# A change to a kernel

A Trainium2 kernel in raw Bass. Each change is traced through the code before it is run; then its result is given, and at the end why.

## The inputs

The reference program's inputs, by name, type and shape:

~~~text
x: float32 [8, 128, 128]
ctx_1024: float32 [8, 77, 128]
mask_Bx1xSxS2_bk1: bool [8, 1, 128, 77]
L0_xattn_Wq: float32 [128, 128]
L0_xattn_bq: float32 [128]
L0_xattn_Wk: float32 [128, 128]
L0_xattn_bk: float32 [128]
L0_xattn_Wv: float32 [128, 128]
L0_xattn_bv: float32 [128]
L0_xattn_Wo: float32 [128, 128]
L0_xattn_bo: float32 [128]
L0_ffn_Wg: float32 [8, 128]
L0_ffn_W1: float32 [8, 512, 128]
L0_ffn_b1: float32 [8, 512]
L0_ffn_Wo: float32 [128, 256]
L0_ffn_bo: float32 [128]
L1_xattn_ln_gamma: float32 [128]
L1_xattn_ln_beta: float32 [128]
L1_xattn_w_q: float32 [128, 1024]
L1_xattn_w_kv: float32 [128, 2048]
L1_xattn_w_out: float32 [1024, 128]
L1_xattn_b_out: float32 [128]
L1_xattn_gate: float32 [1]
L1_ffn_router_w: float32 [128, 16]
L1_ffn_gate_w: float32 [16, 128, 64]
L1_ffn_up_w: float32 [16, 128, 64]
L1_ffn_down_w: float32 [16, 64, 128]
L1_ffn_shared_gate_w: float32 [128, 128]
L1_ffn_shared_up_w: float32 [128, 128]
L1_ffn_shared_down_w: float32 [128, 128]
~~~

## The kernel

This version passes the check below. Parts that the changes do not touch are left out, as marked.

~~~python
from contextlib import ExitStack
import concourse.bass as bass
from concourse import mybir
B, S, D, K, H = 8, 128, 128, 77, 16
HK = H * K
KC = (HK + 127) // 128
KLAST = HK - 128 * (KC - 1)
HD = D // H
OW = HD + 1
NK = B * K
NKH = NK // 2
E0, F0 = 8, 256
EP = 4
E1, F1, FS = 16, 64, 128
EI = E1 * F1
IC = (EI + FS) // 128
HEADS = [(0, 5), (5, 10), (10, 16)]
CHUNKS = [(0, 4), (4, 8), (8, 10)]
PT_BANKS = (3, 4, 7)
START_A, START_B, START_C, START_D = 0, B + .5, 2 * B + 1, 3 * B + 2.5
ICHUNKS = [(0, 4), (4, 8), (8, 9)]
WIDE = 2 * EI + 2 * FS + E1
WPIECE = WIDE // B
EPS, EPS_TOP = 1e-5, 1e-9
MASKED = -1e15
BIG = 3.0e38
def rows_of(c):
    return 128 if c < KC - 1 else KLAST
class Tile:
    def __init__(self, n, odd):
        self.n, self.odd = n, odd
    def back(self, k):
        return Tile(self.n - k, (self.odd + k) % 2)
    def pairs(self, per):
        return (self.n - self.odd) * (per // 2)
    def live(self):
        return not isinstance(self.n, int) or 0 <= self.n < B
def steps(eng, lag, step):
    first = max(2, lag + lag % 2)
    for n in range(first):
        step(Tile(n, n % 2))
    with eng.Fori(0, (B - first) // 2) as i:
        for odd in range(2):
            step(Tile(i * 2 + (first + odd), odd))
    for n in range(B, B + lag):
        step(Tile(n, n % 2))
class Phase:
    def __init__(self, start, ahead, lag, step, before=None):
        self.start, self.ahead, self.lag, self.step, self.before = start, ahead, lag, step, before
        self.first = max(2, lag + lag % 2)
    def slot(self, n):
        return self.start + n - self.ahead
    def part(self, numbers):
        for n in numbers:
            for at in self.step(Tile(n, n % 2)):
                yield self.slot(n) + at
    def loop(self, eng):
        with eng.Fori(0, (B - self.first) // 2) as i:
            for odd in range(2):
                for _ in self.step(Tile(i * 2 + (self.first + odd), odd)):
                    pass
def beside(tail, head):
    a, b = next(tail, None), next(head, None)
    while a is not None or b is not None:
        if b is None or (a is not None and a <= b):
            a = next(tail, None)
        else:
            b = next(head, None)
def joined(eng, phases):
    tail, end = iter(()), 0
    for phase in phases:
        while phase.slot(phase.first) < end:
            phase.first += 2
        if phase.before:
            phase.before()
        beside(tail, phase.part(range(phase.first)))
        phase.loop(eng)
        tail, end = phase.part(range(B, B + phase.lag)), phase.slot(B + phase.lag)
    beside(tail, iter(()))
def wait(eng, sem, value):
    if not isinstance(value, int) or value > 0:
        eng.wait_ge(sem, value)
class Chain:
    def __init__(self, eng, sem, per):
        self.eng, self.sem, self.per = eng, sem, per
    def made(self, ins):
        ins.then_inc(self.sem, 1)
    def need(self, t, k):
        self.eng.wait_ge(self.sem, t.n * self.per + k)
def build(nc, x, ctx_t, mask, w0, cols, rows, w1, b1, wg, wo0, wq, wk, wv, wout, gate, gu, rsh, down,
          ident, hmask, vmask, out):
    f32, f32r, bf16, u8 = mybir.dt.float32, mybir.dt.float32r, mybir.dt.bfloat16, mybir.dt.uint8
    ALU, ACT, AX = mybir.AluOpType, mybir.ActivationFunctionType, mybir.AxisListType
    vw_dram = nc.dram_tensor("vw_scratch", [B, HK, D], f32, kind="Internal").ap()
    with ExitStack() as stack:
        def sb(name, shape, dt=f32, on=stack):
            return on.enter_context(nc.sbuf_tensor(name, shape, dt))
        def sem(name):
            return stack.enter_context(nc.semaphore(name))
        bank = [stack.enter_context(nc.psum_tensor(f"bank{i}", [128, 512], f32)) for i in range(8)]
# ... lines 101 to 125 left out
        var, scale = sb("var", [128, 2]), sb("scale", [128, 2])
# ... lines 127 to 172 left out
            ub = sb("ub", [128, E0, F0], on=phase_b)
            gb = sb("gb", [128, 2, F0], on=phase_b)
            part = sb("part", [128, EP, F0], on=phase_b)
        tg = sb("tg", [128, 3, 512])
# ... lines 177 to 183 left out
        def loaded(eng, *which):
            for n in which:
                eng.wait_ge(load[n], 16)
# ... lines 187 to 204 left out
        b_lg, b_lg_done, b_h, b_tanh, b_u, b_acc = (
            sem("b_lg"), sem("b_lg_done"), sem("b_h"), sem("b_tanh"), sem("b_u"), sem("b_acc"))
        b_neg, b_exp, b_comb = sem("b_neg"), sem("b_exp"), sem("b_comb")
        b_part, b_sum = sem("b_part"), sem("b_sum")
# ... lines 209 to 223 left out
        d_sh, d_gu, d_tanh, d_tanh_sh, d_z, d_sh_done, d_mul = (
            sem("d_sh"), sem("d_gu"), sem("d_tanh"), sem("d_tanh_sh"), sem("d_z"), sem("d_sh_done"), sem("d_mul"))
        d_neg, d_exp, d_comb = sem("d_neg"), sem("d_exp"), sem("d_comb")
# ... lines 227 to 229 left out
        G_K, G_V, G_WQ, G_A, G_M, G_XT, G_Q, G_WG, G_B = 0, 2, 4, 6, 10, 14, 16, 18, 19
        N_B = 2 * H
        N_FIRST = G_B + N_B
        def columns(tensor, t, width):
            return tensor[:, bass.ds(t.n * width, width)]
        def tile_of(tensor, t):
            if isinstance(t.n, int):
                return tensor[:, t.n, :]
            return tensor[:, bass.ds(t.n, 1), :].rearrange("p o d -> p (o d)")
# ... lines 239 to 248 left out
            def store(t):
                sp.wait_ge(vw_act, t.n * 2 + 2)
                sp.wait_ge(vw_dve, t.n * 2 + 2)
                dst = vw_dram[bass.ds(t.n, 1), :, :].rearrange("o (h k) d -> k (o h) d", h=H)
                sp.dma_start(dst, vws[:, t.odd, :, :].rearrange("k a (h d) -> k (a h) d", h=4)).then_inc(vw_stored[t.odd], 16)
# ... lines 254 to 261 left out
            def fetch(t):
                wait(sp, c_y, t.n - 1)
                src = vw_dram[bass.ds(t.n, 1), :, :]
                sp.dma_start(vw[:, t.odd, 0:KC - 1, :],
                             src[:, 0:128 * (KC - 1), :].rearrange("o (c p) d -> p (o c) d", p=128)
                             ).then_inc(c_vw[t.odd], 16)
                sp.dma_start(vw[0:KLAST, t.odd, KC - 1, :],
                             src[:, 128 * (KC - 1):HK, :].rearrange("o p d -> p (o d)")
                             ).then_inc(c_vw[t.odd], 16)
            steps(sp, 0, fetch)
            def result(t):
                sp.wait_ge(d_y_done, t.n + 1)
                sp.dma_start(out[bass.ds(t.n, 1), :, :].rearrange("o s d -> s (o d)"),
                             yb[:, t.odd, :]).then_inc(d_out[t.odd], 16)
# ... lines 276 to 279 left out
        def _(pool):
            ps = nc.gpsimd
            own = [0]
            def link(ins):
                own[0] += 1
                ins.then_inc(pool_first, 1)
                pool.wait_ge(pool_first, own[0])
# ... lines 287 to 289 left out
            def inverse_root(t, var_sem, scale_sem):
                pool.wait_ge(var_sem, t.n + 1)
                u = slice(t.odd, t.odd + 1)
                ps.tensor_tensor(scale[:, u], var[:, u], root[:, 0:1], ALU.pow).then_inc(scale_sem, 1)
# ... lines 294 to 305 left out
            def context(t):
                wait(pool, vw_ready, (t.n - 1) * 4)
                ps.tensor_copy(cb_hi[:, t.odd, :], columns(ctx_hi, t, K))
                ps.tensor_copy(cb_lo[:, t.odd, :], columns(ctx_lo, t, K)).then_inc(cb_done, 1)
                wait(pool, w1t_ready, t.n - 1)
                rows4 = w1_s[:, bass.ds(t.n * 4, 4), :]
                ps.tensor_tensor(w1f[:, t.odd, :, 0:D - 1], rows4[:, :, 0:D - 1],
                                 rows4[:, :, D - 1:D].broadcast_to([128, 4, D - 1]), ALU.subtract)
                ps.tensor_copy(w1f[:, t.odd, :, D - 1], b1_s[:, bass.ds(t.n * 4, 4)]).then_inc(w1_done, 1)
# ... lines 315 to 338 left out
            def step_b(t):
# ... lines 340 to 343 left out
                if t.live():
                    pool.wait_ge(b_u, t.n * E0 + EP)
                    pool.wait_ge(b_comb, t.n + 1)
                    ps.tensor_tensor(part[:, :, :], ub[:, 0:EP, :],
# ... lines 348 to 354 left out
            def before_b():
                pool.wait_ge(tanh_done, 1)
                ps.memset(one[0:1, :], 1.0)
                ps.tensor_scalar(rows_s[:, 2, :], rows_s[:, 2, :], tanh_g[:, 0:1], None, ALU.mult).then_inc(c_bias0, 1)
            def before_c():
                loaded(pool, "gu", "rsh")
# ... lines 361 to 381 left out
            def weigh(t, half):
                pool.wait_ge(d_z, t.n * 2 + half + 1)
                pool.wait_ge(d_comb, t.n + 1)
                if half == 0:
                    wait(pool, d_it6, t.n - 1)
                    wait(pool, d_it5, (t.n - 1) * 2)
                ps.tensor_tensor(
                    inter[:, t.odd, half * 512:(half + 1) * 512].rearrange("p (e f) -> p e f", f=F1),
                    z2[:, half, :].rearrange("p (e f) -> p e f", f=F1),
                    comb[:, t.odd, half * 8:half * 8 + 8].unsqueeze(2).broadcast_to([128, 8, F1]),
                    ALU.mult).then_inc(d_mul, 1)
            def step_d(t):
                yield 0.3
                if t.back(1).live():
                    weigh(t.back(1), 1)
                yield 0.7
                if t.live():
                    weigh(t, 0)
# ... lines 400 to 402 left out
        def _(act):
# ... lines 404 to 409 left out
            def group(g):
                act.wait_ge(first_ready[g % 8], g // 8 + 1)
                return bank[g % 8]
            loaded(act, "ctx")
            ac.activation(ctx_hi[:, :], ctx_s[:, :], ACT.Copy).then_inc(ctx_split, 1)
            loaded(act, "cols")
            for i in range(2):
# ... lines 417 to 423 left out
            loaded(act, "ident")
            ac.activation(idb[:, :], id_s[:, 0, :], ACT.Copy).then_inc(consts_done, 1)
            loaded(act, "gate", "wout")
            ac.activation(tanh_g[:, :], gate_s[:, :], ACT.Tanh).then_inc(tanh_done, 1)
            act.wait_ge(tanh_done, 1)
            act.wait_ge(bd_zero, 2)
            for h in range(2):
                half = slice(64 * h, 64 * h + 64)
                ac.activation(pair_o[half, :, h, :], wout_s[half, :, :], ACT.Copy,
                              scale=tanh_g[half, 0:1]).then_inc(outw_done, 1)
            def wq_group(i):
                g = G_WQ + i
                src = group(g)[:, :].rearrange("p (c d) -> p c d", c=4)
                for h in range(2):
                    half = slice(64 * h, 64 * h + 64)
                    last = ac.activation(pair_q[half, 4 * i:4 * i + 4, h, :], src[half, :, :], ACT.Copy)
                last.then_inc(first_done[g % 8], 1)
            for i in range(2):
                wq_group(i)
            for g0, hi in ((G_A, a_hi), (G_M, m_hi)):
                for i in range(4):
                    ac.activation(hi[:, i * 512:(i + 1) * 512], group(g0 + i)[:, :], ACT.Copy).then_inc(hi_done, 1)
            for i in range(2):
                g = G_XT + i
                ac.activation(xn_t[:, i * 512:(i + 1) * 512], group(g)[:, :], ACT.Copy).then_inc(first_done[g % 8], 1)
            for i in range(2):
                g = G_Q + i
                ac.activation(q_t[:, i * 512:(i + 1) * 512], group(g)[:, :], ACT.Identity,
                              bias=cols_s[:, 0:1]).then_inc(first_done[g % 8], 1)
            g = G_WG
            ac.activation(wgt[:, :], group(g)[:, 0:E0], ACT.Copy).then_inc(first_done[g % 8], 1)
            for i in range(0, N_B, 2):
                g = G_B + i
                ac.activation(b_all[:, 0:4, (i // 2) * K:(i // 2) * K + K],
                              group(g)[:, 0:NKH].rearrange("p (b k) -> p b k", k=K),
                              ACT.Copy).then_inc(first_done[g % 8], 1)
            def step_w(t):
                wait(act, vw_stored[t.odd], t.pairs(16))
                for c in (0, 2):
                    act.wait_ge(vw_ready, t.n * 4 + c + 1)
                    ac.activation(vws[:, t.odd, c, :], bank[c][0:K, :], ACT.Copy).then_inc(vw_act, 1)
                act.wait_ge(w1t_ready, t.n + 1)
                ac.activation(w1_hi[:, bass.ds(t.n, 1), :].rearrange("p o f -> p (o f)"), bank[4 + t.odd][:, :],
                              ACT.Copy).then_inc(w1t_hi, 1)
            act.wait_ge(first_ready[(N_FIRST - 1) % 8], (N_FIRST - 1) // 8 + 1)
            steps(act, 0, step_w)
            for stored in vw_stored:
                act.wait_ge(stored, 16 * (B // 2))
            def probs_a(q, c):
                c0, c1 = CHUNKS[c]
                if c == 0:
                    wait(act, a_ready[6], q.n - 1)
                b = 3 if c != 1 else 4
                act.wait_ge(a_ready[b], q.n * 2 + c // 2 + 1 if b == 3 else q.n + 1)
                src = bank[b][:, 0:(c1 - c0) * 128].rearrange("p (c q) -> p c q", q=128)
                if c < 2:
                    ins = ac.activation(pt[:, q.odd, c0:c1, :], src, ACT.Copy)
                else:
                    ac.activation(pt[:, q.odd, c0:c0 + 1, :], src[:, 0:1, :], ACT.Copy)
                    ins = ac.activation(pt[0:KLAST, q.odd, c0 + 1, :], src[0:KLAST, 1, :], ACT.Copy)
                ins.then_inc(a_done[b], 1)
            def exp_a(t, g):
                h0, h1 = HEADS[g]
                act.wait_ge(a_sub, t.n * 3 + g + 1)
                cut = p[:, t.odd, h0 * K:h1 * K]
                ac.activation(cut, cut, ACT.Exp, scale=HD ** -0.5).then_inc(a_exp, 1)
            def step_a(t):
# ... lines 491 to 493 left out
                if q3.live():
                    act.wait_ge(a_ready[7], q3.n * 3 + 3)
                    ac.activation(columns(xn_t, q3, S), bank[7][:, 256:384], ACT.Copy).then_inc(a_done[7], 1)
                yield 0.2
                if q2.live():
                    act.wait_ge(a_ready[7], q2.n * 3 + 1)
                    ac.activation(ot[:, q2.odd, 0:128], bank[7][:, 0:128], ACT.Copy).then_inc(a_done[7], 1)
                yield 0.3
                if t.live():
# ... lines 503 to 518 left out
            def router_exp(t, n, neg_sem, exp_sem):
                act.wait_ge(neg_sem, t.n + 1)
                ac.activation(ee[:, t.odd, 0:n], lg[:, 0:n], ACT.Exp, bias=neg[:, t.odd:t.odd + 1],
                              accum_out=ssum[:, t.odd:t.odd + 1]).then_inc(exp_sem, 1)
            def halves(t, there, n, used, m, hi_sem):
                act.wait_ge(there, n)
                wait(act, used, m)
                ac.activation(lhs_hi[:, t.odd, :], columns(xn_t, t, S), ACT.Copy).then_inc(hi_sem, 1)
            def tanh_b(t, e):
                act.wait_ge(b_h, t.n * E0 + e + 1)
                ac.activation(th[:, e % 4, :], bank[e % 4][:, F0:2 * F0], ACT.Tanh, scale=0.5).then_inc(b_tanh, 1)
            def step_b(ahead):
# ... lines 531 to 541 left out
                if q2.live():
                    act.wait_ge(b_gt, q2.n + 1)
                    ac.activation(ot[:, q2.odd, :], bank[5][:, 0:256], ACT.Copy).then_inc(b_gt_done, 1)
                yield .35
                if t.live():
                    router_exp(t, E0, b_neg, b_exp)
                if ahead.live():
                    halves(ahead, a_done[7], ahead.n * 3 + 3, b_h, (ahead.n - 1) * E0, b_prep_hi)
                yield .45
                if t.live():
                    tanh_b(t, 2)
                yield .55
                if t.live():
                    tanh_b(t, 3)
                    ac.activation(columns(wide_hi, t, WPIECE), columns(wide_s, t, WPIECE), ACT.Copy).then_inc(wide_act, 1)
                yield .65
                if t.live():
# ... lines 559 to 562 left out
                if q3.live():
                    act.wait_ge(b_xt, q3.n + 1)
                    ac.activation(columns(xn_t, q3, S), bank[7][:, 0:128], ACT.Copy).then_inc(b_xt_done, 1)
            def before_b():
                loaded(act, "gu", "rsh")
            def probs_c(q, c):
# ... lines 569 to 574 left out
                if c < 2:
                    ins = ac.activation(pt[:, q.odd, c0:c1, :], src, ACT.Copy)
                else:
                    ac.activation(pt[:, q.odd, c0:c0 + 1, :], src[:, 0:1, :], ACT.Copy)
                    ins = ac.activation(pt[0:KLAST, q.odd, c0 + 1, :], src[0:KLAST, 1, :], ACT.Copy)
                ins.then_inc(c_pt_done[c], 1)
            def exp_c(t, g):
                h0, h1 = HEADS[g]
                act.wait_ge(c_sub, t.n * 3 + g + 1)
                cut = p[:, t.odd, h0 * K:h1 * K]
                ac.activation(cut, cut, ACT.Exp, scale=64 ** -0.5).then_inc(c_exp, 1)
            def step_c(t):
# ... lines 587 to 595 left out
                if q2.live():
                    probs_c(q2, 2)
                yield 0.6
                if t.live():
                    exp_c(t, 1)
                    exp_c(t, 2)
                yield 0.97
                if q3.live():
                    act.wait_ge(c_xt, q3.n + 1)
                    ac.activation(columns(xn_t, q3, S), bank[6][:, 0:128], ACT.Copy).then_inc(c_xt_done, 1)
            def tanh_d(t, h):
                act.wait_ge(d_gu, t.n * 2 + h + 1)
                ac.activation(tg[:, h, :], bank[2 * h][:, :], ACT.Tanh, scale=0.5).then_inc(d_tanh, 1)
            def step_d(ahead):
                t, q = ahead.back(1), ahead.back(2)
                yield 0
                if q.live():
                    tanh_d(q, 1)
                    act.wait_ge(d_it5, q.n * 2 + 1)
                    ac.activation(it[:, q.odd, 0:4, :], bank[5][:, :].rearrange("p (c q) -> p c q", q=128),
                                  ACT.Copy).then_inc(d_it5_done, 1)
                yield 0.2
                if t.live():
                    router_exp(t, E1, d_neg, d_exp)
                    ac.activation(tg[:, 2, 0:FS], bank[4][:, 0:FS], ACT.Tanh, scale=0.5).then_inc(d_tanh_sh, 1)
                    tanh_d(t, 0)
                yield 0.5
                if ahead.live():
                    halves(ahead, c_xt_done, ahead.n + 1, d_gu, (ahead.n - 1) * 2, d_prep_hi)
                yield 0.6
                if q.live():
                    act.wait_ge(d_it6, q.n + 1)
                    ac.activation(it[:, q.odd, 4:8, :], bank[6][:, :].rearrange("p (c q) -> p c q", q=128),
                                  ACT.Copy).then_inc(d_it6_done, 1)
                    act.wait_ge(d_it5, q.n * 2 + 2)
                    ac.activation(it[:, q.odd, 8, :], bank[5][:, 0:128], ACT.Copy).then_inc(d_it5_done, 1)
            joined(act, [Phase(START_A, 0, 3, step_a), Phase(START_B, 1, 4, step_b, before_b),
                         Phase(START_C, 0, 3, step_c), Phase(START_D, 1, 2, step_d)])
        @block.vector
        def _(dve):
            ve = nc.vector
            own = [0]
            def link(ins):
                own[0] += 1
                ins.then_inc(dve_first, 1)
                dve.wait_ge(dve_first, own[0])
            def group(g):
                dve.wait_ge(first_ready[g % 8], g // 8 + 1)
                return bank[g % 8]
            def row_stats(chain, t):
                chain.made(ve.bn_stats(out=st[:, t.odd, :], in_=tile_of(xr, t)))
            def row_mean(chain, t):
                chain.made(ve.bn_aggr(out=ag[:, t.odd, :], in_=st[:, t.odd, :]))
            def row_var(chain, t, var_sem, twice=False):
                u = t.odd
                chain.need(t, 2)
                ve.tensor_scalar(var[:, u:u + 1], ag[:, u, 1:2], 1.0 + EPS if twice else 1.0,
                                 EPS * EPS if twice else EPS, ALU.mult, ALU.add).then_inc(var_sem, 1)
            def normed(row, t, scale_sem, xh_sem, last=None):
                u = t.odd
                dve.wait_ge(scale_sem, t.n + 1)
                n = D if last is None else D - 1
                if last is not None:
                    ve.memset(xh[:, u, D - 1:D], last)
                ve.tensor_scalar(xh[:, u, 0:n], row[:, 0:n], ag[:, u, 0:1], scale[:, u:u + 1],
                                 ALU.subtract, ALU.mult).then_inc(xh_sem, 1)
# ... lines 662 to 693 left out
            def step_w(t):
                wait(dve, vw_stored[t.odd], t.pairs(16))
                for c in (1, 3):
                    dve.wait_ge(vw_ready, t.n * 4 + c + 1)
                    ve.tensor_copy(vws[:, t.odd, c, :], bank[c][0:K, :]).then_inc(vw_dve, 1)
                dve.wait_ge(w1t_hi, t.n + 1)
                e = bass.ds(t.n, 1)
                ve.tensor_tensor(w1_lo[:, e, :].rearrange("p o f -> p (o f)"), bank[4 + t.odd][:, :],
                                 w1_hi[:, e, :].rearrange("p o f -> p (o f)").bitcast(f32),
                                 ALU.subtract).then_inc(w1t_done, 1)
# ... lines 704 to 712 left out
            def maximum(t, g, scores):
                h0, h1 = HEADS[g]
                dve.wait_ge(scores, t.n * 3 + g + 1)
                ve.tensor_reduce(mx[:, t.odd, h0:h1], bank[g][:, 0:(h1 - h0) * K].rearrange("p (h k) -> p h k", k=K),
                                 AX.X, ALU.max).then_inc(scores_max, 1)
            def minus_max(t, g, first, sub):
                h0, h1 = HEADS[g]
                dve.wait_ge(scores_max, (first + t.n) * 3 + g + 1)
                ve.tensor_tensor(p[:, t.odd, h0 * K:h1 * K].rearrange("p (h k) -> p h k", k=K),
                                 bank[g][:, 0:(h1 - h0) * K].rearrange("p (h k) -> p h k", k=K),
                                 mx[:, t.odd, h0:h1].unsqueeze(2).broadcast_to([128, h1 - h0, K]),
                                 ALU.subtract).then_inc(sub, 1)
            chain_o, chain_ya = Chain(dve, a_chain, 1), Chain(dve, a_chain_y, 2)
            def values(t, c):
# ... lines 727 to 733 left out
                if c < 2:
                    ins = ve.tensor_tensor(dst, src, msk, ALU.mult)
                else:
                    ve.tensor_tensor(dst[:, 0], src[:, 0], msk[:, 0], ALU.mult)
                    ins = ve.tensor_tensor(dst[0:KLAST, 1], src[0:KLAST, 1], msk[0:KLAST, 1], ALU.mult)
# ... lines 739 to 794 left out
            def largest(chain, t, n):
                chain.made(ve.max(out=top[:, :], in_=lg[:, 0:n]))
            def mark_top(chain, t, neg_sem):
                chain.need(t, 2)
                ve.tensor_scalar(neg[:, t.odd:t.odd + 1], top[:, 0:1], -1.0, None, ALU.mult).then_inc(neg_sem, 1)
                chain.made(ve.tensor_copy(mark[:, 0:2], top[:, 0:2]))
            def without_top(chain, t, n):
                chain.made(ve.match_replace(out=lr[:, 0:n + 6], in_to_replace=mark[:, :],
                                            in_values=lg[:, 0:n + 6], imm_value=-BIG))
            def select(t, n, logits_done):
                ve.tensor_tensor(sel[:, 0:n], lr[:, 0:n], lg[:, 0:n], ALU.is_lt).then_inc(logits_done, 1)
            def selected(chain, t, n, logits_done, exp_sem):
                dve.wait_ge(logits_done, t.n + 1)
                dve.wait_ge(exp_sem, t.n + 1)
                chain.made(ve.tensor_tensor(es[:, 0:n], ee[:, t.odd, 0:n], sel[:, 0:n], ALU.mult))
            chain_rb, chain_yb = Chain(dve, b_chain, 10), Chain(dve, b_chain_y, 2)
            def low_half(t, hi_sem, done_sem):
                dve.wait_ge(hi_sem, t.n + 1)
                ve.tensor_tensor(lhs_lo[:, t.odd, :], columns(xn_t, t, S), lhs_hi[:, t.odd, :].bitcast(f32),
                                 ALU.subtract).then_inc(done_sem, 1)
            def gated(t, e):
                dve.wait_ge(b_tanh, t.n * E0 + e + 1)
                if e < EP:
                    wait(dve, b_part, (t.n - 1) * 2 + 1)
                ve.scalar_tensor_tensor(out=ub[:, e, :], in0=th[:, e % 4, :], scalar=1.0,
                                        in1=bank[e % 4][:, 0:F0], op0=ALU.add, op1=ALU.mult).then_inc(b_u, 1)
            def add_expert(q, k):
                if k == 0:
                    dve.wait_ge(b_acc, q.n + 1)
                    dve.wait_ge(b_u, q.n * E0 + E0)
                wait(dve, b_sum, q.n * (E0 - EP) + k)
                ve.scalar_tensor_tensor(out=gb[:, q.odd, :], in0=ub[:, EP + k, :],
                                        scalar=comb[:, q.odd, EP + k:EP + k + 1], in1=gb[:, q.odd, :],
                                        op0=ALU.mult, op1=ALU.add).then_inc(b_sum, 1)
            def step_b(ahead):
                t, q1, q2, q3 = ahead.back(1), ahead.back(2), ahead.back(3), ahead.back(4)
                yield 0
                if q1.live():
                    gated(q1, 6)
                if q3.live():
                    dve.wait_ge(b_y_done, q3.n + 1)
                if q1.live():
                    gated(q1, 7)
                if q3.live():
                    row_stats(chain_yb, q3)
                yield .15
                if t.live():
                    dve.wait_ge(b_lg, t.n + 1)
                    chain_rb.made(ve.tensor_copy(lg[:, 0:E0], bank[4][:, 0:E0]))
                if q3.live():
                    chain_yb.need(q3, 1)
                yield .2
                if t.live():
                    chain_rb.need(t, 1)
                    gated(t, 0)
                    largest(chain_rb, t, E0)
                if q3.live():
                    row_mean(chain_yb, q3)
                if q1.live():
                    add_expert(q1, 0)
                yield .3
                if t.live():
                    mark_top(chain_rb, t, b_neg)
                if q3.live():
                    row_var(chain_yb, q3, b_var, True)
                if t.live():
                    chain_rb.need(t, 3)
                    gated(t, 1)
                    without_top(chain_rb, t, E0)
                if q1.live():
                    add_expert(q1, 1)
                yield .45
                if t.live():
                    chain_rb.need(t, 4)
                    select(t, E0, b_lg_done)
                    gated(t, 2)
                    selected(chain_rb, t, E0, b_lg_done, b_exp)
                if q1.live():
                    add_expert(q1, 2)
                if q3.live():
                    normed(tile_of(xr, q3), q3, b_scale, b_xh, 1.0)
                yield .6
                if t.live():
                    chain_rb.need(t, 5)
                    chain_rb.made(ve.tensor_reduce(s2[:, 0:1], es[:, 0:E0], AX.X, ALU.add))
                    gated(t, 3)
                    chain_rb.need(t, 6)
                    chain_rb.made(ve.scalar_tensor_tensor(out=s2[:, 1:2], in0=ssum[:, t.odd:t.odd + 1],
                                                          scalar=EPS_TOP, in1=s2[:, 0:1],
                                                          op0=ALU.mult, op1=ALU.add))
                if q1.live():
                    add_expert(q1, 3)
                yield .75
                if t.live():
                    chain_rb.need(t, 7)
                    chain_rb.made(ve.reciprocal(s2[:, 2:3], s2[:, 1:2]))
                if ahead.live():
                    low_half(ahead, b_prep_hi, b_prep)
                if t.live():
                    chain_rb.need(t, 8)
                    ve.tensor_scalar(comb[:, t.odd, 0:E0], es[:, 0:E0], s2[:, 2:3], 0.5,
                                     ALU.mult, ALU.mult).then_inc(b_comb, 1)
                    chain_rb.made(ve.tensor_tensor(csum[:, t.odd:t.odd + 1], s2[:, 0:1], s2[:, 2:3], ALU.mult))
                    gated(t, 4)
                    chain_rb.need(t, 9)
                    row = tile_of(xr, t)
                    chain_rb.made(ve.scalar_tensor_tensor(out=row, in0=rows_s[:, 1, :],
                                                          scalar=csum[:, t.odd:t.odd + 1], in1=row,
                                                          op0=ALU.mult, op1=ALU.add))
                yield .9
                if q2.live():
                    dve.wait_ge(b_y, q2.n + 1)
                    chain_rb.need(q2, 10)
                    row = tile_of(xr, q2)
                    ve.tensor_tensor(row, bank[6][:, 0:D], row, ALU.add).then_inc(b_y_done, 1)
                if t.live():
                    gated(t, 5)
            chain_yc = Chain(dve, c_chain_y, 2)
            def row_sum(t, g):
                h0, h1 = HEADS[g]
                dve.wait_ge(c_exp, t.n * 3 + g + 1)
                ins = ve.tensor_reduce(rs[:, t.odd, h0:h1],
                                       p[:, t.odd, h0 * K:h1 * K].rearrange("p (h k) -> p h k", k=K),
                                       AX.X, ALU.add)
                if g == len(HEADS) - 1:
                    ins.then_inc(c_chain, 1)
            def step_c(t):
                q1, q = t.back(1), t.back(3)
                yield 0
                if q1.live():
                    for g in range(len(HEADS)):
                        row_sum(q1, g)
                yield .15
                if q.live():
                    dve.wait_ge(c_y, q.n + 1)
                    row = tile_of(xr, q)
# ... lines 931 to 969 left out
            def before_d():
                link(ve.memset(lg[:, E1:24], BIG))
            def gate(t, h):
                dve.wait_ge(d_tanh, t.n * 2 + h + 1)
                ve.scalar_tensor_tensor(out=z1[:, h, :], in0=tg[:, h, :], scalar=1.0, in1=bank[2 * h][:, :],
                                        op0=ALU.add, op1=ALU.mult).then_inc(d_z1, 1)
            def gate_times_up(t, h):
                dve.wait_ge(d_z1, t.n * 2 + h + 1)
                wait(dve, d_mul, (t.n - 1) * 2 + h + 1)
                ve.tensor_tensor(z2[:, h, :], z1[:, h, :], bank[2 * h + 1][:, :], ALU.mult).then_inc(d_z, 1)
            def step_d(ahead):
# ... lines 981 to 996 left out
                if q.live():
                    gate_times_up(q, 1)
                yield 0.4
                if t.live():
# ... lines 1001 to 1004 left out
                    chain_rd.made(ve.scalar_tensor_tensor(out=z1[:, 2, 0:FS], in0=tg[:, 2, 0:FS], scalar=1.0,
                                                         in1=bank[4][:, 0:FS], op0=ALU.add, op1=ALU.mult))
                    without_top(chain_rd, t, E1)
                    wait(dve, d_it5, (t.n - 1) * 2)
                    chain_rd.need(t, 4)
                    ve.scalar_tensor_tensor(out=inter[:, t.odd, EI:EI + FS], in0=z1[:, 2, 0:FS], scalar=0.5,
                                            in1=bank[4][:, FS:2 * FS], op0=ALU.mult,
                                            op1=ALU.mult).then_inc(d_sh_done, 1)
                    chain_rd.need(t, 5)
                    select(t, E1, d_lg_done)
                    gate(t, 0)
                    selected(chain_rd, t, E1, d_lg_done, d_exp)
                    chain_rd.made(ve.reciprocal(s2[:, 2:3], ssum[:, t.odd:t.odd + 1]))
                yield 0.75
                if ahead.live():
                    low_half(ahead, d_prep_hi, d_prep)
                yield 0.8
                if t.live():
                    gate_times_up(t, 0)
                    chain_rd.need(t, 7)
                    wait(dve, d_mul, (t.n - 1) * 2)
                    ve.tensor_scalar(comb[:, t.odd, :], es[:, :], s2[:, 2:3], 0.5,
                                     ALU.mult, ALU.mult).then_inc(d_comb, 1)
            joined(dve, [Phase(START_A, 0, 3, step_a), Phase(START_B, 1, 4, step_b),
                         Phase(START_C, 0, 3, step_c), Phase(START_D, 1, 3, step_d, before_d)])
        @block.tensor
        def _(pe):
            te = nc.tensor
            def mm3(dst, a_hi_, a_lo_, b_hi_, b_lo_):
                te.matmul(dst, a_hi_, b_hi_, start=True, stop=False)
                te.matmul(dst, a_hi_, b_lo_, start=False, stop=False)
                return te.matmul(dst, a_lo_, b_hi_, start=False, stop=True)
            def group(g):
                if g >= 8:
                    pe.wait_ge(first_done[g % 8], g // 8)
                return bank[g % 8]
            def ready(ins, g):
                ins.then_inc(first_ready[g % 8], 1)
            loaded(pe, "ctx", "w0")
            for g0, w in ((G_K, 1), (G_V, 2)):
                for i in range(2):
                    ready(te.matmul(group(g0 + i)[:, 0:NKH], w0_s[:, w, :], ctx_s[:, i * NKH:(i + 1) * NKH],
# ... lines 1047 to 1083 left out
            pe.wait_ge(wg_done, 1)
            ready(te.transpose(group(G_WG)[:, 0:E0], wg_s[:, :], id_s[0:E0, 0, 0:E0]), G_WG)
            pe.wait_ge(ctx_split, 2)
            for i in range(4):
# ... lines 1088 to 1097 left out
            def step_w(t):
                pe.wait_ge(cb_done, t.n + 1)
                for c in range(4):
                    wait(pe, vw_act if c % 2 == 0 else vw_dve, (t.n - 1) * 2 + c // 2 + 1)
                    cut = slice(c * 512, (c + 1) * 512)
                    mm3(bank[c][0:K, :], cb_hi[:, t.odd, :], cb_lo[:, t.odd, :], m_hi[:, cut],
# ... lines 1104 to 1111 left out
            for i in range(0, 4):
                pe.wait_ge(vw_act if i % 2 == 0 else vw_dve, B * 2)
            pe.wait_ge(w1t_done, B)
            pe.wait_ge(consts_done, 2)
            pe.wait_ge(ones_done, 2)
            def taken(t, sem, value):
                if isinstance(t.n, int) and t.n == 0:
                    pe.wait_ge(sem, value)
            def scores_a(t, g):
                h0, h1 = HEADS[g]
                dst = bank[g][:, 0:(h1 - h0) * K]
                wait(pe, a_sub, (t.n - 1) * 3 + g + 1)
                te.matmul(dst, lhs[:, t.odd, :], kbd[:, t.odd, h0 * K:h1 * K], start=True, stop=False)
                te.matmul(dst.rearrange("p (h k) -> p h k", k=K), idb[:, :],
                          maskneg[:, bass.ds(t.n, 1), :].broadcast_to([128, h1 - h0, K]),
                          start=False, stop=True).then_inc(a_scores, 1)
            def probs(q, c, b, ready, done, n):
                c0, c1 = CHUNKS[c]
                wait(pe, done, n)
                for j in range(c0, c1):
                    m = rows_of(j)
                    last = te.transpose(bank[b][0:m, (j - c0) * 128:(j - c0 + 1) * 128],
                                        p[:, q.odd, j * 128:j * 128 + m], id_s[:, 0, :])
                last.then_inc(ready, 1)
            def values_a(t, c):
                c0, c1 = CHUNKS[c]
                wait(pe, a_done[5], t.n * 3 + c)
                flat = vper[:, t.odd, :, :].rearrange("p a k -> p (a k)")
                for j in range(c0, c1):
                    m, at = rows_of(j), (j * 128) % K
                    last = te.transpose(bank[5][0:m, (j - c0) * 128:(j - c0 + 1) * 128],
                                        flat[:, at:at + m], id_s[:, 0, :])
                last.then_inc(a_ready[5], 1)
# ... lines 1145 to 1198 left out
            def before_b():
                pe.wait_ge(first_done[G_WG % 8], G_WG // 8 + 1)
                loaded(pe, "wo0")
            def experts(t, e0, e1):
                for e in range(e0, e1):
                    if e < 3:
                        taken(t, a_sub, (B - 1) * 3 + e + 1)
                    elif e == 3:
                        taken(t, a_done[3], B * 2)
                    wait(pe, b_u, t.n * E0 + e - 3)
                    mm3(bank[e % 4][:, :], lhs_hi[:, t.odd, :], lhs_lo[:, t.odd, :], w1_hi[:, e, :],
                        w1_lo[:, e, :]).then_inc(b_h, 1)
            def step_b(t):
                q2, q3 = t.back(2), t.back(3)
                yield .05
                if t.live():
                    pe.wait_ge(b_prep, t.n + 1)
                    taken(t, a_done[4], B)
                    wait(pe, b_lg_done, t.n)
                    te.matmul(bank[4][:, 0:E0], lhs_hi[:, t.odd, :].bitcast(f32), wgt[:, :], start=True, stop=False)
                    te.matmul(bank[4][:, 0:E0], lhs_lo[:, t.odd, :].bitcast(f32), wgt[:, :], start=False,
                              stop=True).then_inc(b_lg, 1)
                    experts(t, 0, 1)
# ... lines 1222 to 1224 left out
                if q2.live():
                    pe.wait_ge(b_sum, (q2.n + 1) * (E0 - EP))
                    wait(pe, b_gt_done, q2.n)
                    taken(q2, a_done[5], B * 3)
# ... lines 1229 to 1260 left out
                if t.live():
                    experts(t, 7, E0)
            def before_c():
                pe.wait_ge(c_bias0, 1)
            def step_c(t):
                q2, q3 = t.back(2), t.back(3)
                for g, (h0, h1) in enumerate(HEADS):
                    yield .1 * g
                    if t.live():
                        if g == 0:
                            pe.wait_ge(c_prep, t.n + 1)
                        wait(pe, c_sub, (t.n - 1) * 3 + g + 1)
                        taken(t, b_u, (B - 1) * E0 + 5 + g)
                        te.matmul(bank[g][:, 0:(h1 - h0) * K], lhs[:, t.odd, :],
                                  b_all[:, bass.ds(t.n, 1), h0 * K:h1 * K].rearrange("p o k -> p (o k)"),
                                  start=True, stop=True).then_inc(c_scores, 1)
                for c in range(len(CHUNKS)):
                    yield .3 + .08 * c
                    if q2.live():
                        if c == 0:
                            pe.wait_ge(c_norm, q2.n + 1)
                            taken(q2, b_u, B * E0)
                            taken(q2, b_lg_done, B)
                        if c == 2:
# ... lines 1285 to 1307 left out
            def before_d():
                pe.wait_ge(wide_done, B)
                loaded(pe, "down")
            def wide(t, dst, at, n):
                return mm3(dst, lhs_hi[:, t.odd, :], lhs_lo[:, t.odd, :], wide_hi[:, at:at + n], wide_lo[:, at:at + n])
            def step_d(t):
                q = t.back(1)
                def inner(c, b, ready, done, n):
                    c0, c1 = ICHUNKS[c]
                    wait(pe, done, n)
                    for j in range(c0, c1):
                        last = te.transpose(bank[b][:, (j - c0) * 128:(j - c0 + 1) * 128],
                                            inter[:, q.odd, j * 128:(j + 1) * 128], id_s[:, 0, :])
                    last.then_inc(ready, 1)
                def gate_up(h, up):
                    if not up:
                        wait(pe, d_z, (t.n - 1) * 2 + h + 1)
                    last = wide(t, bank[2 * h + up][:, :], up * EI + h * 512, 512)
                    if up:
                        last.then_inc(d_gu, 1)
                yield 0
                if t.live():
                    pe.wait_ge(d_prep, t.n + 1)
                    taken(t, c_sub, B * 3)
                    taken(t, c_pt_done[0], B)
                    taken(t, c_pt_done[1], B)
                    wait(pe, d_lg_done, t.n)
                    wait(pe, d_sh_done, t.n)
                    wide(t, bank[4][:, 0:2 * FS + E1], 2 * EI, 2 * FS + E1).then_inc(d_sh, 1)
                yield 0.1
                if q.live():
                    pe.wait_ge(d_mul, q.n * 2 + 1)
                    taken(q, c_y_done, B)
                    inner(0, 5, d_it5, d_it5_done, q.n * 2)
                yield 0.15
                if t.live():
                    gate_up(0, 0)
                    gate_up(0, 1)
                    gate_up(1, 0)
                yield 0.5
                if q.live():
                    pe.wait_ge(d_mul, q.n * 2 + 2)
                    taken(q, c_xt_done, B)
                    pe.wait_ge(d_sh_done, q.n + 1)
                    inner(1, 6, d_it6, d_it6_done, q.n)
                    inner(2, 5, d_it5, d_it5_done, q.n * 2 + 1)
                yield 0.6
                if t.live():
                    gate_up(1, 1)
                yield 0.8
                if q.live():
                    pe.wait_ge(d_it5_done, q.n * 2 + 2)
                    pe.wait_ge(d_it6_done, q.n + 1)
                    wait(pe, d_y_done, q.n)
                    taken(q, c_pt_done[2], B)
                    for j in range(IC):
                        last = te.matmul(bank[7][:, 0:D], it[:, q.odd, j, :], down_s[:, j, :],
                                         start=(j == 0), stop=(j == IC - 1))
                    last.then_inc(d_y, 1)
            joined(pe, [Phase(START_A, 0, 3, step_a), Phase(START_B, 0, 3, step_b, before_b),
                        Phase(START_C, 0, 3, step_c, before_c), Phase(START_D, 0, 1, step_d, before_d)])
def kernel(x, ctx_1024, mask_Bx1xSxS2_bk1, L0_xattn_Wq, L0_xattn_bq, L0_xattn_Wk, L0_xattn_bk, L0_xattn_Wv,
# ... lines 1370 to 1409 left out
    for name, a in arrays.items():
        a = np.ascontiguousarray(a)
        feeds[name + "_in"] = a
        args[name] = nc.dram_tensor(name + "_in", a.shape, mybir.dt.from_np(a.dtype), kind="ExternalInput").ap()
    args["out"] = nc.dram_tensor("out_0", (B, S, D), mybir.dt.float32, kind="ExternalOutput").ap()
# ... lines 1415 to 1417 left out
~~~

## The check

Each version is built for the chip and then run in the instruction-level simulator with its race detector on. The run must end, and the outputs must be finite and agree with the reference within bounds. A version can fail by a data race, a semaphore race, a deadlock, NaN or inf, wrong values, a read of memory that it has not written, or a refusal by the build. The simulator fills memory that was never written with NaN and refuses most reads of bytes that still belong to an earlier tile.

## Change 1, to the kernel above

~~~diff
--- before.py
+++ after.py
@@ -611,14 +611,16 @@
                 yield 0
                 if q.live():
                     tanh_d(q, 1)
+                yield 0.2
+                if t.live():
+                    router_exp(t, E1, d_neg, d_exp)
+                    ac.activation(tg[:, 2, 0:FS], bank[4][:, 0:FS], ACT.Tanh, scale=0.5).then_inc(d_tanh_sh, 1)
+                    tanh_d(t, 0)
+                yield .4
+                if q.live():
                     act.wait_ge(d_it5, q.n * 2 + 1)
                     ac.activation(it[:, q.odd, 0:4, :], bank[5][:, :].rearrange("p (c q) -> p c q", q=128),
                                   ACT.Copy).then_inc(d_it5_done, 1)
-                yield 0.2
-                if t.live():
-                    router_exp(t, E1, d_neg, d_exp)
-                    ac.activation(tg[:, 2, 0:FS], bank[4][:, 0:FS], ACT.Tanh, scale=0.5).then_inc(d_tanh_sh, 1)
-                    tanh_d(t, 0)
                 yield 0.5
                 if ahead.live():
                     halves(ahead, c_xt_done, ahead.n + 1, d_gu, (ahead.n - 1) * 2, d_prep_hi)
@@ -816,6 +818,8 @@
                 dve.wait_ge(b_tanh, t.n * E0 + e + 1)
                 if e < EP:
                     wait(dve, b_part, (t.n - 1) * 2 + 1)
+                else:
+                    wait(dve, b_sum, (t.n - 1) * (E0 - EP) + e - EP + 1)
                 ve.scalar_tensor_tensor(out=ub[:, e, :], in0=th[:, e % 4, :], scalar=1.0,
                                         in1=bank[e % 4][:, 0:F0], op0=ALU.add, op1=ALU.mult).then_inc(b_u, 1)
             def add_expert(q, k):
@@ -850,8 +854,6 @@
                     largest(chain_rb, t, E0)
                 if q3.live():
                     row_mean(chain_yb, q3)
-                if q1.live():
-                    add_expert(q1, 0)
                 yield .3
                 if t.live():
                     mark_top(chain_rb, t, b_neg)
@@ -861,16 +863,12 @@
                     chain_rb.need(t, 3)
                     gated(t, 1)
                     without_top(chain_rb, t, E0)
-                if q1.live():
-                    add_expert(q1, 1)
                 yield .45
                 if t.live():
                     chain_rb.need(t, 4)
                     select(t, E0, b_lg_done)
                     gated(t, 2)
                     selected(chain_rb, t, E0, b_lg_done, b_exp)
-                if q1.live():
-                    add_expert(q1, 2)
                 if q3.live():
                     normed(tile_of(xr, q3), q3, b_scale, b_xh, 1.0)
                 yield .6
@@ -882,25 +880,30 @@
                     chain_rb.made(ve.scalar_tensor_tensor(out=s2[:, 1:2], in0=ssum[:, t.odd:t.odd + 1],
                                                           scalar=EPS_TOP, in1=s2[:, 0:1],
                                                           op0=ALU.mult, op1=ALU.add))
-                if q1.live():
-                    add_expert(q1, 3)
                 yield .75
                 if t.live():
                     chain_rb.need(t, 7)
                     chain_rb.made(ve.reciprocal(s2[:, 2:3], s2[:, 1:2]))
                 if ahead.live():
                     low_half(ahead, b_prep_hi, b_prep)
+                if q1.live():
+                    add_expert(q1, 0)
                 if t.live():
                     chain_rb.need(t, 8)
                     ve.tensor_scalar(comb[:, t.odd, 0:E0], es[:, 0:E0], s2[:, 2:3], 0.5,
                                      ALU.mult, ALU.mult).then_inc(b_comb, 1)
                     chain_rb.made(ve.tensor_tensor(csum[:, t.odd:t.odd + 1], s2[:, 0:1], s2[:, 2:3], ALU.mult))
                     gated(t, 4)
+                if q1.live():
+                    add_expert(q1, 1)
+                if t.live():
                     chain_rb.need(t, 9)
                     row = tile_of(xr, t)
                     chain_rb.made(ve.scalar_tensor_tensor(out=row, in0=rows_s[:, 1, :],
                                                           scalar=csum[:, t.odd:t.odd + 1], in1=row,
                                                           op0=ALU.mult, op1=ALU.add))
+                if q1.live():
+                    add_expert(q1, 2)
                 yield .9
                 if q2.live():
                     dve.wait_ge(b_y, q2.n + 1)
@@ -909,6 +912,8 @@
                     ve.tensor_tensor(row, bank[6][:, 0:D], row, ALU.add).then_inc(b_y_done, 1)
                 if t.live():
                     gated(t, 5)
+                if q1.live():
+                    add_expert(q1, 3)
             chain_yc = Chain(dve, c_chain_y, 2)
             def row_sum(t, g):
                 h0, h1 = HEADS[g]
@@ -1020,11 +1025,11 @@
                     low_half(ahead, d_prep_hi, d_prep)
                 yield 0.8
                 if t.live():
-                    gate_times_up(t, 0)
                     chain_rd.need(t, 7)
                     wait(dve, d_mul, (t.n - 1) * 2)
                     ve.tensor_scalar(comb[:, t.odd, :], es[:, :], s2[:, 2:3], 0.5,
                                      ALU.mult, ALU.mult).then_inc(d_comb, 1)
+                    gate_times_up(t, 0)
             joined(dve, [Phase(START_A, 0, 3, step_a), Phase(START_B, 1, 4, step_b),
                          Phase(START_C, 0, 3, step_c), Phase(START_D, 1, 3, step_d, before_d)])
         @block.tensor
@@ -1334,15 +1339,17 @@
                     wait(pe, d_lg_done, t.n)
                     wait(pe, d_sh_done, t.n)
                     wide(t, bank[4][:, 0:2 * FS + E1], 2 * EI, 2 * FS + E1).then_inc(d_sh, 1)
-                yield 0.1
+                yield 0.15
+                if t.live():
+                    gate_up(0, 0)
+                    gate_up(0, 1)
+                yield .35
                 if q.live():
                     pe.wait_ge(d_mul, q.n * 2 + 1)
                     taken(q, c_y_done, B)
                     inner(0, 5, d_it5, d_it5_done, q.n * 2)
-                yield 0.15
-                if t.live():
-                    gate_up(0, 0)
-                    gate_up(0, 1)
+                yield .4
+                if t.live():
                     gate_up(1, 0)
                 yield 0.5
                 if q.live():
~~~

### Trace

1. Hunks in order.
- ACT `step_d`: the `bank[5]`→`it[:, q.odd, 0:4]` copy (wait `d_it5`, inc `d_it5_done`) moves behind `router_exp`, the `tg[:, 2]` tanh and `tanh_d(t, 0)`.
- DVE `gated`: new `b_sum` wait for `e >= EP`, touching `ub`.
- DVE `step_b`, five hunks: `add_expert(q1, 0..3)` move late; order becomes add0, `comb` write, `gated(t, 4)`, add1, add2, `gated(t, 5)`, add3 (`ub`, `gb`, `comb`, `b_sum`).
- DVE `step_d`: `gate_times_up(t, 0)` moves behind the `comb` write (`d_comb`, `d_z`).
- PE `step_d`: `gate_up(0, 0)`, `gate_up(0, 1)` (banks 0, 1) move ahead of `inner(0, 5, ...)`; `gate_up(1, 0)` follows it.

2. New wait, with `E0 - EP = 4`. `add_expert(q, k)` brings `b_sum` to 4q+k+1. `gated(t, e)` needs 4(t-1)+e-3. Can it wait on an increment issued later on the DVE?
- `gated(t, 4)`: 4(t-1)+1, from add0 of q1 = t-1, issued earlier in the step.
- `gated(t, 5)`: 4(t-1)+2, from add1, earlier.
- `gated(q1, 6)`, `gated(q1, 7)`: 4(q1-1)+3 and +4, from add2, add3 of the previous step.
- t=0: values -3 to 0, integers, skipped by `wait`. t=1: 1, 2, then 3, 4. t=4: 13 to 16. t=7: 25, 26, 27, 28; final `b_sum` 32.
- The loop: `first = max(2, 4)` = 4, so t = ahead-1 ≥ 3 and q1 ≥ 2; the smallest register value is 4·1+3 = 7, positive.
Each wait names exactly the add that reads `ub[:, EP + k]` before the overwrite, so the write-after-read is closed.

3. Read side of `ub`. add0 keeps `dve.wait_ge(b_u, q.n * E0 + E0)`; that count comes from `gated(q1, 7)` at the head of the step. The adds chain on `gb` through `wait(dve, b_sum, q.n * 4 + k)`. `comb[:, q.odd]` of q1 is the other parity from the `comb[:, t.odd]` write between add0 and add1; that write overwrites the slot read by tile t-2's adds, and add0 has already waited for `b_sum` = 4(t-1), all four of them.

4. Can `b_acc` close a cycle? add0 needs `b_acc >= q1+1` and now comes later. Before it sit `gated(t, 0..3)`, whose `ub` write waits on `b_part >= 2(t-1)+1`; previously `gated(t, 1..3)` followed add0. Pool's `part` product for t-1 needs `b_u` and `b_comb` from the previous step only. The rest of Pool's `step_b` is left out.

5. Does the late `b_sum` block PE? PE step n waits `b_sum >= (q2.n + 1) * 4` with q2 = n-2, produced at the end of DVE's step with t = n-1. That step needs `b_tanh`/`b_h` for experts 0 to 5 of n-1, `b_y` for tile n-3 (PE step n-1), and `low_half(n)`, which needs ACT `halves` with `b_h >= (n-1)·8`. Nothing comes from PE step n. At the tail, add3 of tile 7 falls in step ahead=9, inside lag 4.

6. PE `step_d`, banks 0 and 1. `gate_up(0, 0)` keeps `wait(pe, d_z, (t.n - 1) * 2 + 1)`, which covers `gate_times_up(t-1, 0)`, itself behind `d_z1` and `d_tanh`. For t=0 the banks are released by `taken(t, c_sub, B * 3)` at yield 0, still earlier. `gate_up(1, 0)` waits `d_z >= 2t`; for t=0 banks 2 rest on the same `c_sub`. `d_gu` increments keep their order, h=0 then h=1.

7. Cycle among ACT, PE, DVE, Pool in phase D, t = n, q = n-1. ACT `tanh_d(n, 0)` needs `d_gu >= 2n+1`, now issued by PE before `inner(0)`. ACT's copy then needs `d_it5 >= 2q+1` from `inner(0)`, which needs `d_mul >= 2q+1` (Pool `weigh(q, 0)`: `d_z` 2q+1, `d_comb` q+1, both from DVE's previous step) and `d_it5_done >= 2q` from ACT's previous step. `router_exp(n)` needs `d_neg` from the DVE, after `gate_times_up(q, 1)`, which needs `tanh_d(q, 1)`, still first on ACT. The DVE line `wait(dve, d_it5, (t.n - 1) * 2)` refers to tile t-2's `inner(2)`. `inner(2)` needs `d_it5_done` 2q+1, from the moved copy, whose own wait is only for `inner(0)`. For n=1: `d_mul` 1, `d_it5` 1, `d_it5_done` 1. No edge points backwards; DVE lines 981 to 996 and 1001 to 1004 are left out.

8. `it[:, q.odd, 0:4]` is overwritten after `d_it5`, attached to a transpose issued after tile q-2's down matmuls; matmuls complete in program order per the Trainium skill's PSUM page. Bank 5 alternates writer and reader through `d_it5`/`d_it5_done` unchanged.

9. DVE `step_d` swap. The `comb` write waits `d_mul >= 2(t-1)`, `weigh(t-2, 1)`, the last reader of that parity; this never depended on `gate_times_up(t, 0)`. `chain_rd.need(t, 7)` covers `es` and `s2`. `weigh(t, 0)` waits on both semaphores, in either order.

10. Seams. The moved yields stay increasing. PE's D head at 26.65, 26.85+1 sits among C's tail, and `taken(q, c_y_done, B)` is reached later than before. DVE's B tail adds slip later within their slots, against C's head; `taken(t, b_u, ...)` is unaffected, but whether `ub`/`gb` of `phase_b` alias phase C buffers is in left-out lines.

11. No fault follows from the printed lines. The riskiest new access is `gated(t, 4)` writing `ub[:, 4]` right after add0 reads it, closed by `wait(dve, b_sum, (t.n - 1) * (E0 - EP) + e - EP + 1)`. The remaining exposure lies at the unseen seams. The forecast is a pass.

Verdict before the run: it passes the check (chance of passing: 77 in 100).

### Result

The version passed the check.

## Why change 1 passed

A near version failed with a data race:

~~~text
RaceCondition: Single-core race (core 0)
WRITE(ub) without proper synchronization with prior op READ(ub) which is DVE instruction #264, but this WRITE is only synchronized with DVE instructions through #262.
Prior Instruction I-2104 : DVE TensorScalarPtr wait:S[b_u]>=8 out=[dt.float32@gb_set:[[512, 128], [1, 256]]] in=[dt.float32@ub_set+1024:[[2048, 128], [1, 256]], dt.float32@comb_set+4:[[32, 128], [1, 1]], dt.float32@gb_set:[[512, 128], [1, 256]]] op0=AluOpType.mult reverse0=False op1=AluOpType.add reverse1=False apply_transpose=False is_tensor_scalar_addr=False is_scalar_tensor_tensor=True is_tensor_tensor_scan=False negate_second_output=False  update:S[b_sum]++1
[cut]
~~~

From that version to this one:

~~~diff
--- before.py
+++ after.py
@@ -819,4 +819,6 @@
                 if e < EP:
                     wait(dve, b_part, (t.n - 1) * 2 + 1)
+                else:
+                    wait(dve, b_sum, (t.n - 1) * (E0 - EP) + e - EP + 1)
                 ve.scalar_tensor_tensor(out=ub[:, e, :], in0=th[:, e % 4, :], scalar=1.0,
                                         in1=bank[e % 4][:, 0:F0], op0=ALU.add, op1=ALU.mult).then_inc(b_u, 1)
~~~

The exposed place is `ub[:, EP + k, :]` on the DVE. With the adds moved late, `add_expert(q1, 0)` reads `ub[:, 4, :]` only three instructions ahead of `gated(t, 4)`, which overwrites it.

The near version's message names that reader, I-2104. `ub_set+1024` is 4·256, slot 4; `comb_set+4` is parity 0, column 4; `b_u>=8` is tile 0. The writer is cut from the message; the only printed write of `ub[:, 4, :]` is `gated(t, 4)`, and the next one after this read is tile 1's. By the message, the write is synchronized only through #262 while the read is #264. That fits `chain_rb.need(t, 8)`, which names the `reciprocal` issued before `low_half` and the add.

The deciding rule comes from the message: for the race detector, order on the DVE's queue does not order a write after a read; a wait or an explicit drain must. The added wait gives (1-1)·4+4-4+1 = 1, exactly I-2104's `b_sum` increment. For tile 1, e = 5, 6, 7 give 2, 3, 4, each the add that reads that slot.

In the original kernel all four adds stood before the `reciprocal`, so `chain_rb.need(t, 8)` ordered them ahead of `gated(t, 4)` to `gated(q1, 7)`. The Trainium skill's page "VectorE: DVE Perf Modes" measures a same-engine read-after-write hazard and does not say whether this write-after-read harms a chip; not run.

The trace in hindsight. Step 2 decided it: each `b_sum` value matches the add that reads the slot, and each increment is issued earlier on the DVE. Its counts hold, as does step 5's "add3 of tile 7 falls in step ahead=9". One count in step 1 is false: the diff has four hunks in the DVE's `step_b`, not five; it does not bear on the verdict. Steps 4, 7 and 10 rested on left-out lines (Pool's `step_b`, the DVE's `step_d` head, `phase_b` aliasing). The pass settles those for the simulator only: no deadlock and no race at the seams.

To carry over. When a read is moved later on the DVE, close to a write of the same slot, find which semaphore wait used to stand between them and check that an explicit drain stands between them or that a wait on or before the writer still counts that very read's increment or that of a later DVE compute instruction, tile by tile.
